# Two compressed-interaction layers with batch normalisation, summed over the embedding axis

A Trainium2 kernel in Tile, and a series of changes to it. Each change is traced through the code, then its result is given.

The first phase walks 128 tiles of 512 sites: VectorE multiplies field pairs, TensorE contracts them with symmetrised weights into PSUM, and ScalarE adds the bias and splits kept channels, stored to DRAM in `hs`, from direct ones. The second phase runs 64 values of `c` in four stages each: ScalarE puts the scaled kept channels into the two-slot `factors` pool, VectorE and GpSimd form products and sums of products, and TensorE accumulates a Strassen-like scheme into four `ps` banks. `combine` is a generator whose parts for one `c` are run by `next` calls spread over the following iterations. `queue` fixes the issue order on each engine through `tc.issue_after`, while Tile orders every read, write and slot reuse. The tail turns the gathered statistics into scale and shift, applies them to `d2` and stores that part of the output.

## The reference

~~~python
import numpy as np
import jax
import jax.numpy as jnp
def _softmax(x, axis=-1):
    return jax.nn.softmax(x, axis=axis)
def _gelu(x):
    return jax.nn.gelu(x, approximate=True)
def _silu(x):
    return jax.nn.silu(x)
def _sigmoid(x):
    return jax.nn.sigmoid(x)
def _layernorm(x, axis=-1, eps=1e-5):
    m = jnp.mean(x, axis=axis, keepdims=True)
    v = jnp.var(x, axis=axis, keepdims=True)
    return (x - m) / jnp.sqrt(v + eps)
def _scatter_add(tgt, idx, src, axis=0):
    return tgt.at[idx].add(src)
def _segment_sum(src, seg, n):
    return jax.ops.segment_sum(src, seg, n)
kernel_name = 'mk_rec_standalone_d1_rec_eca47e'
def setup_inputs(seed: int = 0):
    np.random.seed(seed)
    _w = jnp.asarray
    def _rec_inputs():
        import jax
        import jax.numpy as jnp
        _rk = jax.random.key(seed)
        r_x = -0.000520686 + 1.00062 * jax.random.normal(jax.random.fold_in(_rk, 1), (4096, 32, 16), jnp.float32)
        return r_x
    r_x = _rec_inputs()
    def _L0_rec_setup():
        import jax, jax.numpy as jnp
        import numpy as np
        EPS = 1e-05
        ROWS, FIELDS, EMB = (4096, 32, 16)
        def _batchnorm(h, gamma, beta):
            mean = jnp.mean(h, axis=(0, 2), keepdims=True)
            var = jnp.var(h, axis=(0, 2), keepdims=True)
            return (h - mean) * jax.lax.rsqrt(var + EPS) * gamma[None, :, None] + beta[None, :, None]
        def _cin_layer(out, x, W, b, gamma, beta):
            r, _, e = x.shape
            h = jnp.einsum('rne,rfe->rnfe', out, x).reshape(r, -1, e)
            h = jnp.einsum('rce,oc->roe', h, W) + b[None, :, None]
            return _batchnorm(h, gamma, beta)
        key = jax.random.key(seed)
        k = jax.random.split(key, 5)
        x = jax.random.normal(k[0], (ROWS, FIELDS, EMB), dtype=jnp.float32)
        W1 = jax.random.normal(k[1], (128, 1024), dtype=jnp.float32) * (1.0 / np.sqrt(1024))
        b1 = jax.random.normal(k[2], (128,), dtype=jnp.float32) * 0.01
        W2 = jax.random.normal(k[3], (128, 2048), dtype=jnp.float32) * (1.0 / np.sqrt(2048))
        b2 = jax.random.normal(k[4], (128,), dtype=jnp.float32) * 0.01
        g1 = jnp.ones((128,), jnp.float32)
        beta1 = jnp.zeros((128,), jnp.float32)
        g2 = jnp.ones((128,), jnp.float32)
        beta2 = jnp.zeros((128,), jnp.float32)
        return {'x': x, 'W1': W1, 'b1': b1, 'g1': g1, 'beta1': beta1, 'W2': W2, 'b2': b2, 'g2': g2, 'beta2': beta2}
    _L0_rec_all = _L0_rec_setup()
    _L0_rec_in = {k: v for k, v in _L0_rec_all.items() if k in ('W1', 'b1', 'g1', 'beta1', 'W2', 'b2', 'g2', 'beta2', )}
    del _L0_rec_all
    return {
        "r_x": r_x,
        "L0_rec_W1": _L0_rec_in["W1"],
        "L0_rec_b1": _L0_rec_in["b1"],
        "L0_rec_g1": _L0_rec_in["g1"],
        "L0_rec_beta1": _L0_rec_in["beta1"],
        "L0_rec_W2": _L0_rec_in["W2"],
        "L0_rec_b2": _L0_rec_in["b2"],
        "L0_rec_g2": _L0_rec_in["g2"],
        "L0_rec_beta2": _L0_rec_in["beta2"],
    }
def reference(r_x, L0_rec_W1, L0_rec_b1, L0_rec_g1, L0_rec_beta1, L0_rec_W2, L0_rec_b2, L0_rec_g2, L0_rec_beta2):
    import jax
    import jax.numpy as jnp
    def _L0_rec_ref(x, W1, b1, g1, beta1, W2, b2, g2, beta2):
        import jax, jax.numpy as jnp
        import numpy as np
        EPS = 1e-05
        ROWS, FIELDS, EMB = (4096, 32, 16)
        def _batchnorm(h, gamma, beta):
            mean = jnp.mean(h, axis=(0, 2), keepdims=True)
            var = jnp.var(h, axis=(0, 2), keepdims=True)
            return (h - mean) * jax.lax.rsqrt(var + EPS) * gamma[None, :, None] + beta[None, :, None]
        def _cin_layer(out, x, W, b, gamma, beta):
            r, _, e = x.shape
            h = jnp.einsum('rne,rfe->rnfe', out, x).reshape(r, -1, e)
            h = jnp.einsum('rce,oc->roe', h, W) + b[None, :, None]
            return _batchnorm(h, gamma, beta)
        h1 = _cin_layer(x, x, W1, b1, g1, beta1)
        out, direct1 = (h1[:, :64], h1[:, 64:])
        direct2 = _cin_layer(out, x, W2, b2, g2, beta2)
        agg = jnp.concatenate([direct1, direct2], axis=1)
        return agg.sum(axis=-1)
    y = _L0_rec_ref(r_x, L0_rec_W1, L0_rec_b1, L0_rec_g1, L0_rec_beta1, L0_rec_W2, L0_rec_b2, L0_rec_g2, L0_rec_beta2)
    return y
~~~

## The kernel

This version passes the check below.

~~~python
from contextlib import ExitStack, nullcontext
import concourse.bass as bass
import concourse.tile as tile
from concourse import mybir
from concourse._compat import with_exitstack
FP = mybir.dt.float32
AF = mybir.ActivationFunctionType
ALU = mybir.AluOpType
AX = mybir.AxisListType
P = 128
ROWS, FIELDS, EMB = 4096, 32, 16
SITES = ROWS * EMB
HALF = SITES // 2
T = 512
NC = HALF // T
NT = 2 * NC
RT = T // EMB
KEEP = 64
EPS = 1e-5
WRAP = 48
GROUP = 8
SG = 20
LAST = 4
STAGES = (3, 0, 1, 2)
DIFF = 16
BEGIN = 6
ENDING = 4
@with_exitstack
def tile_cin(ctx: ExitStack, tc: tile.TileContext, xa, xb, xr, w1, w1m, w2, bn, out):
    nc = tc.nc
    const = ctx.enter_context(tc.tile_pool(name="const", bufs=1))
    dram = ctx.enter_context(tc.tile_pool(name="dram", bufs=1, space=bass.MemoryType.DRAM))
    sums = ctx.enter_context(tc.tile_pool(name="sums", bufs=1))
    spool = ctx.enter_context(tc.tile_pool(name="spool", bufs=2))
    epool = ctx.enter_context(tc.tile_pool(name="epool", bufs=2))
    bpool = ctx.enter_context(tc.tile_pool(name="bpool", bufs=2))
    apool = ctx.enter_context(tc.tile_pool(name="apool", bufs=6))
    psum = ctx.enter_context(tc.tile_pool(name="psum", bufs=6, space=bass.MemoryType.PSUM))
    factors = ctx.enter_context(tc.tile_pool(name="factors", bufs=2, space=bass.MemoryType.PSUM))
    low, high = slice(0, KEEP), slice(KEEP, P)
    def load_bn():
        bn_sb = const.tile([P, 6], FP, tag="bn", name="bn_sb")
        nc.scalar.dma_start(bn_sb, bn)
        return bn_sb
    eps = const.tile([P, 1], FP, tag="eps", name="eps")
    nc.vector.memset(eps, EPS)
    nc.scalar.activation(const.tile([P, 1], FP, tag="sd", name="table"), eps, AF.Sqrt)
    class Stats:
        def __init__(self, name, tiles, more):
            self.name = name
            full, rest = divmod(tiles - LAST, SG)
            self.sizes = [SG] * full + [rest] * (rest > 0) + [LAST]
            n = len(self.sizes)
            self.groups = const.tile([P, n + more, 3], FP, tag=f"groups{name}", name=f"groups{name}")
            self.more = self.groups[:, n:]
            for g, size in enumerate(self.sizes):
                nc.vector.memset(self.groups[:, g, 0:1], float(size * T))
            self.group = self.at = 0
        def add(self, h):
            if self.at == 0:
                self.stats = spool.tile([P, SG, 6], FP, tag=f"stats{self.name}", name=f"stats{self.name}")
            nc.vector.bn_stats(self.stats[:, self.at, :], h)
            self.at += 1
            if self.at == self.sizes[self.group]:
                group = self.groups[:, self.group]
                nc.vector.bn_aggr(group[:, 1:3], self.stats[:, : self.at].rearrange("p a b -> p (a b)"))
                nc.vector.tensor_scalar(group[:, 2:3], group[:, 2:3], float(self.at * T), None, ALU.mult)
                self.at = 0
                self.group += 1
    class ScaleShift:
        def __init__(self, ss, rows, groups, gamma, beta, factor=1.0):
            self.groups = groups.rearrange("p a b -> p (a b)")[rows]
            self.gamma, self.beta, self.factor, self.ss = gamma[rows], beta[rows], factor, ss[rows]
            mv = const.tile([P, 2], FP, tag="mv", name="mv")
            columns = (const.tile([P, 1], FP, tag=tag, name=tag) for tag in ("sd", "ve", "mean", "r", "c", "rg"))
            self.mv = mv[rows]
            self.sd, self.half_ve, self.mean, self.r, self.c, self.rg = (column[rows] for column in columns)
            self.eps = eps[rows]
        def moments(self):
            return nc.vector.bn_aggr(self.mv, self.groups)
        def root(self):
            return nc.scalar.activation(self.sd, self.mv[:, 1:2], AF.Sqrt, bias=self.eps)
        def negatives(self):
            nc.vector.tensor_scalar(self.half_ve, self.mv[:, 1:2], EPS, -0.5, ALU.add, ALU.mult)
            return nc.vector.tensor_scalar(self.mean, self.mv[:, 0:1], -self.factor, None, ALU.mult)
        def inverse(self):
            nc.vector.reciprocal(self.r, self.sd)
            return nc.vector.tensor_scalar(self.c, self.r, self.r, self.half_ve, ALU.mult, ALU.mult)
        def scaled(self):
            return nc.scalar.activation(self.rg, self.r, AF.Identity, scale=self.gamma)
        def results(self):
            nc.vector.tensor_scalar(self.ss[:, 0:1], self.c, 1.5, self.rg, ALU.add, ALU.mult)
            return nc.vector.tensor_scalar(self.ss[:, 1:2], self.mean, self.ss[:, 0:1], self.beta, ALU.mult, ALU.add)
        def all(self):
            for step in (self.moments, self.root, self.negatives, self.inverse, self.scaled, self.results):
                step()
    def load_a(c, i):
        a = apool.tile([P, 2 * T], FP, tag="a", name="a")
        nc.sync.dma_start(a, hs[c][16 * i : 16 * (i + 1), :].unsqueeze(1).to_broadcast([16, 8, 2 * T]))
        return a
    def load_b(c):
        b = bpool.tile([P, 4, T], FP, tag="b", name="b")
        at = xb.offset + 2 * c * WRAP * T
        nc.sync.dma_start(b, bass.AP(xb.tensor, at, [[0, 16], [4 * T, 8], [1, 4 * T]]))
        return b
    def load_bx(c):
        bx = bpool.tile([P, 4, T], FP, tag="bx", name="bx")
        at = xb.offset + ((2 * c + 1) * WRAP + 2) * T
        nc.sync.dma_start(bx[:, 2:4], bass.AP(xb.tensor, at, [[0, 16], [4 * T, 8], [1, 2 * T]]))
        d = diffs[c // DIFF][c % DIFF * 8 : (c % DIFF + 1) * 8, :]
        to = bx[:, 0:2].rearrange("p q t -> p (q t)")
        nc.sync.dma_start(to, d.unsqueeze(0).to_broadcast([16, 8, 2 * T]))
        return bx
    def load_x(g, k):
        at = xb.offset + ((2 * DIFF * g + 1) * WRAP + 2 * k) * T
        nc.sync.dma_start(xs[:, k], bass.AP(xb.tensor, at, [[2 * WRAP * T, DIFF], [4 * T, 8], [1, 2 * T]]))
    def negate(part):
        x = xs[:, 0, part * T : (part + 1) * T]
        return nc.scalar.activation(x, x, AF.Identity, scale=-1.0)
    def difference(part):
        to = slice(part * T // 2, (part + 1) * T // 2)
        return nc.vector.tensor_reduce(xd[:, to], xs[:, :, to].rearrange("p k t -> p t k"), AX.X, ALU.add)
    def store_difference(g):
        return nc.scalar.dma_start(diffs[g], xd)
    EARLY = []
    for g in range(NC // DIFF):
        at = 14 + 24 * g
        EARLY += [(at + 2 * k, lambda g=g, k=k: load_x(g, k)) for k in range(2)]
        EARLY += [(at + 12 + 2 * k, lambda k=k: negate(k)) for k in range(2)]
        EARLY += [(at + 16 + 2 * k, lambda k=k: difference(k)) for k in range(4)]
        EARLY += [(at + 23, lambda g=g: store_difference(g))]
    early = []
    EARLY += [(75, lambda: early.append(load_b(0))), (83, lambda: early.append(load_bx(0)))]
    EARLY += [(91 + 8 * k, lambda i=i: early.append(load_a(0, i))) for k, i in enumerate(STAGES)]
    loads = []
    def loaded(c):
        if c == 0:
            b, bx, *a = early
        else:
            with tc.issue_after(loads[-1].ins):
                b, bx = load_b(c), load_bx(c)
                a = [load_a(c, i) for i in STAGES]
        return dict(zip(STAGES, a)), b, bx
    lasts = {}
    def queue(engine, make):
        with tc.issue_after(lasts[engine].ins) if engine in lasts else nullcontext():
            lasts[engine] = make()
        return lasts[engine]
    ones = epool.tile([P, T], FP, tag="ed", name="ones")
    nc.vector.memset(ones, 1.0)
    begun = factors.tile([P, T], FP, tag="f", name="begun")
    for _ in range(BEGIN):
        nc.tensor.matmul(begun, ones[:, :P], ones, start=True, stop=True)
    select = bpool.tile([KEEP, 4, 16, 8], FP, tag="b", name="select")
    nc.gpsimd.memset(select, 1.0)
    nc.gpsimd.affine_select(
        out=select,
        in_=select,
        pattern=[[-16, 4], [-1, 16], [0, 8]],
        compare_op=ALU.is_equal,
        fill=0.0,
        base=0,
        channel_multiplier=1,
    )
    spread = const.tile([KEEP, P], FP, tag="spread", name="spread")
    block = const.tile([KEEP, 4], FP, tag="block", name="block")
    hs = [dram.tile([KEEP, 2 * T], FP, tag=f"h{c}", name=f"h{c}") for c in range(NC)]
    diffs = [dram.tile([P, 2 * T], FP, tag=f"x{g}", name=f"x{g}") for g in range(NC // DIFF)]
    d1 = sums.tile([P, ROWS // 2], FP, tag="sum", name="d1")
    stats1 = Stats(1, NT - ENDING, 2 * ENDING)
    ss1 = const.tile([P, 2], FP, tag="ss1", name="ss1")
    with ExitStack() as one:
        lpool = one.enter_context(tc.tile_pool(name="lpool", bufs=4))
        rpool = one.enter_context(tc.tile_pool(name="rpool", bufs=1))
        opool = one.enter_context(tc.tile_pool(name="opool", bufs=2))
        kpool = one.enter_context(tc.tile_pool(name="kpool", bufs=3))
        xpool = one.enter_context(tc.tile_pool(name="xpool", bufs=1))
        zpool = one.enter_context(tc.tile_pool(name="zpool", bufs=4))
        wpool = one.enter_context(tc.tile_pool(name="wpool", bufs=1))
        xs = xpool.tile([P, 2, 2 * T], FP, tag="x", name="xs")
        xd = xpool.tile([P, 2 * T], FP, tag="xd", name="xd")
        def load_rem(g):
            r = rpool.tile([P, 2 * T], FP, tag="r", name="r")
            with tc.issue_after(loads[-1].ins) if loads else nullcontext():
                nc.sync.dma_start(r, bass.AP(xr.tensor, xr.offset + g * P * 2 * T, [[2 * T, P], [1, 2 * T]]))
            return r
        def load_main(t):
            a = lpool.tile([P, 2 * T], FP, tag="a", name="a")
            nc.sync.dma_start(
                a, bass.AP(xa.tensor, xa.offset + t * FIELDS * 2 * T, [[2 * T, FIELDS], [0, 4], [1, 2 * T]])
            )
            b = lpool.tile([P, 2 * T], FP, tag="b", name="b")
            at_b = bass.AP(xb.tensor, xb.offset + (t * WRAP + 2) * T, [[T, FIELDS], [4 * T, 4], [1, 2 * T]])
            loads.append(nc.sync.dma_start(b, at_b))
            return a, b
        w1_sb = wpool.tile([P, 6, P], FP, tag="w1", name="w1_sb")
        nc.scalar.dma_start(w1_sb, w1)
        w1m_sb = zpool.tile([P, 6, P], FP, tag="z", name="w1m_sb")
        nc.scalar.dma_start(w1m_sb, w1m)
        bn_sb = load_bn()
        w2_sb = const.tile([P, 16, P], FP, tag="w2", name="w2_sb")
        s_sb = const.tile([P, 4, 4, 2, KEEP], FP, tag="s", name="s_sb")
        neg_sb = const.tile([P, 2, 2, KEEP], FP, tag="neg", name="neg_sb")
        b1, g1, beta1, b2, g2, beta2 = (bn_sb[:, k : k + 1] for k in range(6))
        nc.gpsimd.tensor_tensor(w1_sb, w1_sb, w1m_sb, ALU.add)
        def combine_weights():
            w = w2_sb.rearrange("p (i j) o -> p i j o", j=4)
            a11, a21, a12, a22 = (w[:, :, j : j + 2, m] for j in (0, 2) for m in (low, high))
            s1, s2, s3, s4 = (s_sb[:, k] for k in range(4))
            minus = []
            for q in range(2):
                minus.append((neg_sb[:, q, 0], a21[:, STAGES[0], q], a11[:, STAGES[0], q], ALU.subtract))
                nc.vector.tensor_scalar(neg_sb[:, q, 1], a21[:, STAGES[0], q], -1.0, None, ALU.mult)
            for to, x, y, op in (
                (s1, a21, a22, ALU.add),
                (s2, s1, a11, ALU.subtract),
                (s3, a11, a21, ALU.subtract),
                (s4, a12, s2, ALU.subtract),
                *minus,
            ):
                nc.vector.tensor_tensor(to, x, y, op)
        pss = {}
        eds = {}
        late_evictions = []
        kept = {}
        def finish(t):
            c, half = divmod(t, 2)
            ps = pss.pop(t)
            to = slice(half * KEEP, (half + 1) * KEEP)
            if half == 0:
                eds[c] = epool.tile([P, T], FP, tag="ed", name="ed")
                kept[c] = kpool.tile([KEEP, 2 * T], FP, tag="h", name="kept")
            ed = eds[c]
            e = opool.tile([P, T], FP, tag="e", name="e")
            nc.scalar.activation(e, ps, AF.Identity, bias=b1)
            stats1.add(e)
            h = kept[c]
            nc.scalar.activation(h[:, half * T : (half + 1) * T], ps[:KEEP, :], AF.Identity, bias=b1[:KEEP])
            if half == 1:
                nc.scalar.dma_start(hs[c], kept.pop(c))
            done = nc.scalar.activation(ed[to, :], ps[KEEP:, :], AF.Identity, bias=b1[KEEP:])
            if half == 1:
                sum_direct(c)
            return done
        def sum_direct(c):
            return nc.vector.tensor_reduce(
                d1[:, c * RT : (c + 1) * RT],
                eds.pop(c).rearrange("p (r e) -> p r e", e=EMB),
                AX.X,
                ALU.add,
            )
        def leftovers(r):
            zr = rpool.tile([P, T], FP, tag="zr", name="zr")
            nc.vector.tensor_tensor(zr, r[:, :T], r[:, T:], ALU.mult)
            return zr
        def add_leftovers(t, zr):
            for k in range(4):
                rows = slice(32 * k, 32 * (k + 1))
                ended = t == k == 0
                nc.tensor.matmul(
                    pss[t + k], w1_sb[rows, 4 + t % GROUP // 4, :], zr[rows, :], start=not ended, stop=ended
                )
        def multiply_main(z, a, b, k):
            n = k.stop - k.start
            return nc.vector.tensor_tensor(
                z[:, k],
                a.rearrange("p (a t) -> p a t", a=2)[:, k].unsqueeze(2).to_broadcast([P, n, 2, T]),
                b.rearrange("p (b t) -> p b t", b=2).unsqueeze(1).to_broadcast([P, n, 2, T]),
                ALU.mult,
            )
        ending = NT - ENDING
        main = [load_main(0)]
        r = load_rem(0)
        for t in range(NT - ENDING):
            s = t % GROUP
            if s == 4 and t + 4 < NT:
                r = load_rem(t // GROUP + 1)
            if t + 1 < NT:
                main.append(load_main(t + 1))
            if s == 0 and t > 0:
                zr = leftovers(r)
            z = zpool.tile([P, 2, 2, T], FP, tag="z", name="z")
            for k in (slice(0, 1), slice(1, 2)) if t == 0 else (slice(0, 2),):
                product = multiply_main(z, *main[0], k)
            main.pop(0)
            if t == 0:
                with tc.issue_after(product.ins):
                    zr = leftovers(r)
            if s % 4 == 0:
                for k in range(4):
                    pss[t + k] = psum.tile([P, T], FP, tag="ps", name="ps")
            if s % 4 == 0 and t > 0:
                add_leftovers(t, zr)
            for m in range(4):
                nc.tensor.matmul(
                    pss[t], w1_sb[:, m, :], z[:, m // 2, m % 2, :], start=(t == m == 0), stop=(t > 0 and m == 3)
                )
            if t == 0:
                add_leftovers(t, zr)
            if t > 0 and t < ending - 1:
                evicted = finish(t - 1)
            if t == 20:
                combine_weights()
                b1_swapped = const.tile([P, 1], FP, tag="b1s", name="b1_swapped")
                for x, y in ((low, high), (high, low)):
                    nc.vector.tensor_copy(b1_swapped[x], b1[y])
            if t == 0:
                continue
            with tc.issue_after(loads[-1].ins), tc.issue_after(product.ins), tc.issue_after(evicted.ins):
                if t == 12:
                    nc.vector.tensor_reduce(spread, select.rearrange("k i n f -> k (n f) i"), AX.X, ALU.max)
                if t == 14:
                    nc.vector.tensor_reduce(block, select.rearrange("k i n f -> k i (n f)"), AX.X, ALU.max)
                if t == 6:
                    nc.sync.dma_start(w2_sb, w2)
                for at, load in EARLY:
                    if t == at:
                        load()
        half_of = (low, high)
        def matmul(ps, w, z, start, stop):
            queue("pe", lambda: nc.tensor.matmul(ps, w, z, start=start, stop=stop))
        def add_halves(banks, zs, direct, ks, begun, ended):
            for m in range(4):
                for k in ks:
                    matmul(
                        banks[k][half_of[(k + direct) % 2]],
                        w1_sb[:, m, half_of[direct]],
                        zs[k][:, m // 2, m % 2, :],
                        m == 0 and not begun,
                        m == 3 and ended,
                    )
        def add_leftovers_halves(banks, zr, direct, begun):
            for k in range(ENDING):
                rows = slice(32 * k, 32 * (k + 1))
                to = banks[k][half_of[(k + direct) % 2]]
                matmul(to, w1_sb[rows, 5, half_of[direct]], zr[rows, :], k not in begun, k in begun)
        zs = []
        for k in range(ENDING):
            if k + 1 < ENDING:
                main.append(load_main(ending + k + 1))
            zs.append(zpool.tile([P, 2, 2, T], FP, tag="z", name="z"))
            queue("dve", lambda: multiply_main(zs[k], *main.pop(0), slice(0, 2)))
        with tc.issue_after(lasts["dve"].ins):
            for t in (ending - 2, ending - 1):
                evicted = finish(t)
        banks = [psum.tile([P, T], FP, tag="ps", name="ps") for _ in range(ENDING)]
        add_leftovers_halves(banks, zr, 0, ())
        for c in range(NC - ENDING // 2, NC):
            ks = tuple(2 * c + half - ending for half in range(2))
            add_halves(banks, zs, 0, ks, True, True)
            h = kpool.tile([KEEP, 2 * T], FP, tag="h", name="kept")
            for half, k in enumerate(ks):
                at = half_of[half]
                to = h[:, half * T : (half + 1) * T]
                bias = (b1, b1_swapped)[half][at]
                with tc.issue_after(evicted.ins):
                    queue("act", lambda: nc.scalar.activation(to, banks[k][at], AF.Identity, bias=bias))
                stats = stats1.more[low, 2 * k : 2 * k + 2].rearrange("p a b -> p (a b)")
                queue("dve", lambda: nc.vector.bn_stats(stats, to))
            nc.scalar.dma_start(hs[c], h)
        kept_ss = ScaleShift(ss1, low, stats1.groups, g1, beta1)
        queue("dve", kept_ss.moments)
        queue("act", kept_ss.root)
        queue("dve", kept_ss.negatives)
        queue("dve", kept_ss.inverse)
        queue("act", kept_ss.scaled)
        queue("dve", kept_ss.results)
        blocks = const.tile([KEEP, 4, 2], FP, tag="blocks", name="blocks")
        queue(
            "dve",
            lambda: nc.vector.tensor_tensor(
                blocks,
                block.unsqueeze(2).to_broadcast([KEEP, 4, 2]),
                ss1[low, 0:2].unsqueeze(1).to_broadcast([KEEP, 4, 2]),
                ALU.mult,
            ),
        )
        keep_ps = factors.tile([P, 4, 2], FP, tag="f", name="keep_ps")
        keep = const.tile([P, 4, 2], FP, tag="keep", name="keep")
        for c in range(NC - ENDING // 2, NC):
            eds[c] = epool.tile([P, T], FP, tag="ed", name="ed")
            ks = tuple(2 * c + half - ending for half in range(2))
            if c < NC - 1:
                add_halves(banks, zs, 1, ks, False, False)
                add_leftovers_halves(banks, zr, 1, ks)
                matmul(keep_ps, spread, blocks, True, True)
                queue("dve", lambda: nc.vector.tensor_copy(keep, keep_ps))
            else:
                add_halves(banks, zs, 1, ks, True, True)
            for half, k in enumerate(ks):
                at = half_of[1 - half]
                bias = (b1, b1_swapped)[half][at]
                to = eds[c][half_of[half]]
                def evict(to=to, at=at, bias=bias, k=k):
                    return nc.scalar.activation(to, banks[k][at], AF.Identity, bias=bias)
                if c < NC - 1:
                    queue("act", evict)
                else:
                    late_evictions.append(evict)
    direct = const.tile([P, 2], FP, tag="direct", name="direct")
    def direct_factors():
        for half in range(2):
            for k, factor in enumerate((1.0, float(EMB))):
                to = direct[half * KEEP : (half + 1) * KEEP, k : k + 1]
                last = nc.scalar.activation(to, ss1[high, k : k + 1], AF.Identity, scale=factor)
        return last
    def scale_direct(part):
        d = d1[:, part * T : (part + 1) * T]
        return nc.scalar.activation(d, d, AF.Identity, scale=direct[:, 0:1], bias=direct[:, 1:2])
    def write_direct():
        for half in range(2):
            nc.sync.dma_start(
                out[:KEEP, half * (ROWS // 2) : (half + 1) * (ROWS // 2)],
                d1[half * KEEP : (half + 1) * KEEP, :],
            )
    z2pool = ctx.enter_context(tc.tile_pool(name="z2pool", bufs=3))
    tpool = ctx.enter_context(tc.tile_pool(name="tpool", bufs=2))
    upool = ctx.enter_context(tc.tile_pool(name="upool", bufs=3))
    cpool = ctx.enter_context(tc.tile_pool(name="cpool", bufs=1))
    d2 = sums.tile([P, 2, NC, RT], FP, tag="sum2", name="d2")
    MOST = NC - 2
    groups_x = const.tile([P, 5, 3], FP, tag="groupsx", name="groups_x")
    groups2 = const.tile([P, 2, 5, 3], FP, tag="groups2", name="groups2")
    for group in (groups_x, groups2[:, 0]):
        nc.vector.memset(group[:, 0, 0:1], float(MOST * T))
    groups_of = (groups_x, groups2[:, 0])
    squares = const.tile([P, 2, MOST], FP, tag="squares", name="squares")
    totals = const.tile([P, 2, 4], FP, tag="totals", name="totals")
    first = const.tile([P, 2, 6], FP, tag="first", name="first")
    center = const.tile([P, 2, 1], FP, tag="center", name="center")
    moments = const.tile([P, 2, 4], FP, tag="moments", name="moments")
    unread = cpool.tile([P, T], mybir.dt.bfloat16, tag="unread", name="unread")
    def find_center():
        for s in range(2):
            done = nc.vector.bn_aggr(moments[:, s, 0:2], first[:, s])
        return done
    def add_square(c, s, e):
        return nc.scalar.activation(
            unread, e[:, s], AF.Square, bias=center[:, s], accum_out=squares[:, s, c : c + 1]
        )
    def sum_up(to, source, scale=1.0):
        return nc.scalar.activation(
            unread[:, : source.shape[-1]], source, AF.Identity, scale=scale, accum_out=to
        )
    def add_total(g, s):
        d = d2[:, s, 16 * g : min(16 * (g + 1), MOST)].rearrange("p c r -> p (c r)")
        return sum_up(totals[:, s, g : g + 1], d)
    def most(s):
        n = MOST * T
        mean, total, off, square = (moments[:, s, k : k + 1] for k in range(4))
        group = groups_of[s][:, 0]
        yield lambda: sum_up(total, totals[:, s], scale=1.0 / n)
        yield lambda: sum_up(square, squares[:, s])
        yield lambda: nc.scalar.activation(group[:, 1:2], total, AF.Identity)
        yield lambda: nc.scalar.activation(off, total, AF.Square, bias=center[:, s])
        yield lambda: nc.scalar.activation(group[:, 2:3], off, AF.Identity, scale=float(-n), bias=square)
    def swap_group(which):
        for x, y in ((low, high), (high, low)):
            last = nc.scalar.activation(groups2[x, 1, which], groups_x[y, which], AF.Identity)
        return last
    beta2_emb = const.tile([P, 1], FP, tag="beta2e", name="beta2_emb")
    nc.scalar.activation(beta2_emb, beta2, AF.Identity, scale=float(EMB))
    b2_swapped = const.tile([P, 1], FP, tag="b2s", name="b2_swapped")
    for x, y in ((low, high), (high, low)):
        nc.vector.tensor_copy(b2_swapped[x], b2[y])
    direct_stats = const.tile([P, ENDING // 2, 6], FP, tag="dstats", name="direct_stats")
    direct_ss = ScaleShift(ss1, high, stats1.groups, g1, beta1)
    def stats_direct(k):
        for half, rows in enumerate((low, high)):
            to = stats1.more[high, 4 * k + 2 * half : 4 * k + 2 * half + 2].rearrange("p a b -> p (a b)")
            source = direct_stats[rows, k]
            sums_left.append(lambda to=to, source=source: nc.scalar.activation(to, source, AF.Identity))
        return nc.vector.bn_stats(direct_stats[:, k], eds[NC - ENDING // 2 + k])
    def moments_direct():
        direct_ss.moments()
        sums_left.append(direct_ss.root)
        return direct_ss.negatives()
    def inverse_direct():
        sums_left.append(direct_ss.scaled)
        return direct_ss.inverse()
    idle = [lambda k=k: stats_direct(k) for k in range(ENDING // 2)]
    idle += [lambda c=c: sum_direct(c) for c in range(NC - ENDING // 2, NC)]
    idle += [moments_direct, inverse_direct, direct_ss.results]
    def dve(make):
        return queue("dve", make)
    def act(to, source, **scale_bias):
        return queue("act", lambda: nc.scalar.activation(to, source, AF.Identity, **scale_bias))
    def add(to, x, y):
        return dve(lambda: nc.vector.tensor_tensor(to, x, y, ALU.add))
    def multiply(z, a, b):
        a = a.unsqueeze(1).unsqueeze(1).to_broadcast([P, 2, 2, T])
        dve(lambda: nc.vector.tensor_tensor(z, a, b.rearrange("p (k q) t -> p k q t", k=2), ALU.mult))
    def multiply_part(z, a, b, q):
        a = a.unsqueeze(1).to_broadcast([P, 2, T])
        dve(lambda: nc.vector.tensor_tensor(z[:, :, q], a, b.rearrange("p (k q) t -> p k q t", k=2)[:, :, q], ALU.mult))
    def factor(a, i, half):
        f = factors.tile([P, T], FP, tag="f", name="f")
        act(f, a[:, half * T : (half + 1) * T], scale=keep[:, i, 0:1], bias=keep[:, i, 1:2])
        return f
    def weights(i, q):
        w = [w2_sb[:, 4 * i + j, m] for j in (q, 2 + q) for m in (low, high)]
        return w + [s_sb[:, k, i, q, :] for k in range(4)]
    class Sums:
        def __init__(self):
            banks = [psum.tile([P, T], FP, tag="ps", name=name) for name in ("x21", "x62", "x34", "x57")]
            x21, x62, x34, x57 = self.banks = banks
            self.of = {
                0: x21[low], 1: x21[high], 6: x62[low], 2: x62[high], 3: x34[low], 4: x34[high], 5: x57[low], 7: x57[high]
            }
            self.started = set()
        def matmul(self, x, w, b, stop=False):
            start = x not in self.started
            self.started.add(x)
            queue("pe", lambda: nc.tensor.matmul(self.of[x], w, b, start=start, stop=stop))
    def sum_first(z):
        t2 = tpool.tile([P, 2, T], FP, tag="t2", name="t2")
        queue("pool", lambda: nc.gpsimd.tensor_tensor(t2[:, 0], z[:, 1, 0], z[:, 0, 0], ALU.add))
        return t2
    def sum_rest(z, b11, t2):
        t14 = upool.tile([P, 2, 2, T], FP, tag="t14", name="t14")
        add(t2[:, 1], z[:, 1, 1], b11)
        twice = t2.unsqueeze(1).to_broadcast([P, 2, 2, T])
        queue("pool", lambda: nc.gpsimd.tensor_tensor(t14, z[:, 2:4], twice, ALU.subtract))
        return t2, t14
    class Stage:
        def __init__(self, sums_, i, z, t, ends):
            self.sums, self.ends = sums_, ends
            self.w = [weights(i, q) for q in range(2)]
            self.b11, self.t3, self.b22, self.b21 = ([z[:, k, q] for q in range(2)] for k in range(4))
            if t is not None:
                t2, t14 = t
                self.t2, self.t1, self.t4 = ([x[:, q] for q in range(2)] for x in (t2, t14[:, 0], t14[:, 1]))
        def one(self, x, k, b, q):
            self.sums.matmul(x, self.w[q][k], b[q], self.ends and q == 1)
        def ordinary(self):
            for q in range(2):
                a11, a21, a12, a22, s1, s2, s3, s4 = self.w[q]
                minus_s3, minus_a21 = (neg_sb[:, q, k] for k in range(2))
                for x, u, y, v in ((3, s4, 2, a11), (5, s1, 4, a21)):
                    self.sums.matmul(x, u, self.b22[q])
                    self.sums.matmul(y, v, self.b11[q])
                for x, u, y, v in ((3, minus_s3, 2, a12), (5, minus_a21, 4, a22)):
                    self.sums.matmul(x, u, self.t3[q])
                    self.sums.matmul(y, v, self.b21[q])
        def x2(self):
            for q, x in ((1, 0), (0, 2)):
                self.sums.matmul(x, self.w[q][2], self.b21[q], self.ends)
        def x31(self):
            for q in range(2):
                self.one(3, 7, self.b22, q)
                self.one(1, 0, self.b11, q)
        def x67(self):
            for q in range(2):
                self.one(6, 5, self.t2, q)
                self.one(7, 6, self.t3, q)
        def x54(self):
            for q in range(2):
                self.one(5, 4, self.t1, q)
                self.one(4, 3, self.t4, q)
    def combine(c, sums_):
        x21, x62, x34, x57 = sums_.banks
        both = cpool.tile([P, T], FP, tag="both", name="both")
        act(both[low], x21[high])
        act(both[high], x21[high], bias=b2_swapped[high])
        e = cpool.tile([P, 2, T], FP, tag="e", name="e")
        act(e[high, 0], x21[low])
        yield
        add(both, both, x62)
        yield
        u2 = cpool.tile([P, T], FP, tag="u2", name="u2")
        act(u2[low], both[low], bias=b2[low])
        act(u2[high], both[low], bias=b2_swapped[low])
        yield
        u3 = cpool.tile([P, T], FP, tag="u3", name="u3")
        add(u3, u2, x57)
        yield
        act(e[low, 0], u3[high])
        act(x57[high], both[high])
        yield
        add(e[:, 1], u3, x34)
        yield
        if 0 < c < MOST:
            queue("act", lambda: add_square(c, 1, e))
        yield
        add(e[:, 0], e[:, 0], x57)
        yield
        if c == 0:
            for s in range(2):
                dve(lambda: nc.vector.bn_stats(first[:, s], e[:, s]))
            dve(find_center)
            for s in range(2):
                act(center[:, s], moments[:, s, 0:1], scale=-1.0)
        if c < MOST:
            for s in range(2 if c == 0 else 1):
                queue("act", lambda: add_square(c, s, e))
        else:
            at = slice(1 + 2 * (c - MOST), 3 + 2 * (c - MOST))
            for s in range(2):
                stats = groups_of[s][:, at].rearrange("p a b -> p (a b)")
                dve(lambda: nc.vector.bn_stats(stats, e[:, s]))
                if s == 0:
                    queue("act", lambda: swap_group(at))
        yield
        dve(
            lambda: nc.vector.tensor_reduce(
                d2[:, :, c, :], e.rearrange("p s (r e) -> p s r e", e=EMB), AX.X, ALU.add
            )
        )
        if c % 16 == 15 or c == MOST - 1:
            sums_left.extend(lambda s=s: add_total(c // 16, s) for s in range(2))
        if c == MOST - 1:
            for s in range(2):
                sums_left.extend(most(s))
            sums_left.append(lambda: swap_group(slice(0, 1)))
        yield
    sums_left = late_evictions
    steps, steps_before = iter(()), iter(())
    waiting = None
    following = loaded(0)
    f1 = factor(following[0][STAGES[0]], STAGES[0], 0)
    for c in range(NC):
        raw, b, bx = following
        sums_ = Sums()
        for k, i in enumerate(STAGES):
            z = z2pool.tile([P, 4, 2, T], FP, tag="zz", name="zz")
            t = None
            if c == k == 0:
                f2 = factor(raw[i], i, 1)
                for q in range(2):
                    multiply_part(z[:, 0::3], f1, b, q)
                    multiply_part(z[:, 1:3], f2, bx, q)
            else:
                multiply(z[:, 0::3], f1, b)
                if k == 1:
                    next(steps, None)
                f2 = factor(raw[i], i, 1)
                b11 = factors.tile([P, T], FP, tag="f", name="b11")
                act(b11, z[:, 0, 1])
                if k == 1:
                    next(steps, None)
                multiply(z[:, 1:3], f2, bx)
                t2 = sum_first(z)
            next(steps_before if k == 0 else steps, None)
            if k == 3 and idle:
                dve(idle.pop(0))
            if c > 0 or k > 0:
                t = sum_rest(z, b11, t2)
            if k < 3:
                f1 = factor(raw[STAGES[k + 1]], STAGES[k + 1], 0)
            elif c + 1 < NC:
                following = loaded(c + 1)
                f1 = factor(following[0][STAGES[0]], STAGES[0], 0)
            next(steps, None)
            for _ in range(min(len(sums_left), 4 if c == NC - 1 else 1)):
                queue("act", sums_left.pop(0))
            stage = Stage(sums_, i, z, t, k == 3)
            if waiting:
                waiting.x54()
            if c == k == 0:
                stage.ordinary()
            else:
                stage.x2()
                stage.x31()
                stage.x67()
            if c > 0 or k > 0:
                waiting = stage
            if c == 9 and k == 2:
                queue("act", direct_factors)
            if 10 <= c < 14 and k == 2:
                queue("act", lambda: scale_direct(c - 10))
            if c == 15 and k == 2:
                with tc.issue_after(loads[-1].ins):
                    write_direct()
        steps, steps_before = combine(c, sums_), steps
    waiting.x54()
    assert not sums_left and not idle
    next(steps_before)
    for _ in range(9):
        next(steps)
    ss2 = const.tile([P, 2], FP, tag="ss2", name="ss2")
    ScaleShift(ss2, slice(0, P), groups2.rearrange("p s g k -> p (s g) k"), g2, beta2_emb, float(EMB)).all()
    swapped = const.tile([P, 2], FP, tag="swapped", name="swapped")
    dx, dy = (d2[:, s].rearrange("p c r -> p (c r)") for s in range(2))
    part = ROWS // 4
    def write(engine, d, k, places):
        for half, m, first in places:
            at = first + k * part
            to = out[KEEP + m * KEEP : KEEP + (m + 1) * KEEP, at : at + part]
            engine.dma_start(to, d[half, k * part : (k + 1) * part])
    def scale(d, k, ss):
        d = d[:, k * part : (k + 1) * part]
        dve(lambda: nc.vector.tensor_scalar(d, d, ss[:, 0:1], ss[:, 1:2], ALU.mult, ALU.add))
    in_x = ((low, 1, ROWS // 2), (high, 0, 0))
    in_y = ((high, 1, 0), (low, 0, ROWS // 2))
    scale(dy, 0, ss2)
    write(nc.sync, dy, 0, in_y)
    act(swapped[low], ss2[high])
    act(swapped[high], ss2[low])
    act(dx[:, :part], dx[:, :part], scale=swapped[:, 0:1], bias=swapped[:, 1:2])
    write(nc.scalar, dx, 0, in_x)
    with tc.issue_after(lasts["dve"].ins):
        next(steps)
    scale(dy, 1, ss2)
    write(nc.sync, dy, 1, in_y)
    scale(dx, 1, swapped)
    write(nc.scalar, dx, 1, in_x)
def kernel(**inputs):
    import numpy as np
    import concourse.bacc as bacc
    from concourse.bass_utils import run_bass_kernel_spmd
    x = np.asarray(inputs["r_x"])
    w1 = np.asarray(inputs["L0_rec_W1"])
    w2 = np.asarray(inputs["L0_rec_W2"])
    xt = x.transpose(1, 0, 2).reshape(FIELDS, 2, NC, T).transpose(2, 1, 0, 3).reshape(NT, FIELDS, T)
    n = np.arange(FIELDS)
    xa = np.stack([xt, xt[:, (n + 2) % FIELDS]], axis=2)
    xb = xt[:, np.arange(WRAP) % FIELDS]
    xr = np.stack([xt[:, :16], xt[:, 16:]], axis=2).reshape(NT // GROUP, GROUP // 4, 4, 16, 2, T)
    xr = xr.transpose(0, 2, 1, 3, 4, 5).reshape(NT // GROUP, P, 2, T)
    w1nf = w1.reshape(P, FIELDS, FIELDS)
    w1t = np.zeros((P, 6, P), w1.dtype)
    w1m = np.zeros((P, 6, P), w1.dtype)
    for a in range(2):
        for b in range(2):
            for g in range(4):
                i, j = (n + 2 * a) % FIELDS, (n + 4 * g + 2 + b) % FIELDS
                w1t[4 * n + g, 2 * a + b] = w1nf[:, i, j].T
                if (i != j).all():
                    w1m[4 * n + g, 2 * a + b] = w1nf[:, j, i].T
    lo = np.arange(16)
    for q in range(4):
        for u in range(2):
            w1t[32 * q + 16 * u + lo, 4 + u] = w1nf[:, lo, lo + 16].T
            w1m[32 * q + 16 * u + lo, 4 + u] = w1nf[:, lo + 16, lo].T
    w2t = np.ascontiguousarray(w2.reshape(P, 4, 16, 8, 4).transpose(2, 3, 1, 4, 0)).reshape(P, 16, P)
    bn = np.stack(
        [np.asarray(inputs[f"L0_rec_{k}"]) for k in ("b1", "g1", "beta1", "b2", "g2", "beta2")], axis=1
    )
    nc = bacc.Bacc("TRN2", target_bir_lowering=False, num_devices=1)
    arrays, args = {}, []
    for name, a in (("xa", xa), ("xb", xb), ("xr", xr), ("w1", w1t), ("w1m", w1m), ("w2", w2t), ("bn", bn)):
        a = np.ascontiguousarray(a)
        arrays[f"in_{name}"] = a
        args.append(
            nc.dram_tensor(f"in_{name}", a.shape, mybir.dt.from_np(a.dtype), kind="ExternalInput").ap()
        )
    out = nc.dram_tensor("out", (KEEP + P, ROWS), FP, kind="ExternalOutput").ap()
    with tile.TileContext(nc) as tc:
        tile_cin(tc, *args, out)
    r = run_bass_kernel_spmd(nc, [arrays], core_ids=[0])
    return np.ascontiguousarray(r.results[0]["out"].T)
~~~

## The check

Each version is built for the chip and then run in the instruction-level simulator with its race detector on. The run must end, and the outputs must be finite and agree with the reference within bounds. A version can fail by a data race (a PSUM bank conflict among them), a semaphore race, a deadlock, NaN or inf, wrong values, a read of memory that it has not written, or a refusal by the build. The simulator fills memory that was never written with NaN and refuses most reads of bytes that still belong to an earlier tile. Tile gives a tile its slot at its first write; tiles of one tag take their slots in the order in which the code first writes them, while other ready work may be reordered; a deadlock over slots is found when the kernel is built.

## Change 1, to the kernel above

~~~diff
--- before.py
+++ after.py
@@ -517,7 +517,7 @@
         queue("pool", lambda: nc.gpsimd.tensor_tensor(t2[:, 0], z[:, 1, 0], z[:, 0, 0], ALU.add))
         return t2
     def sum_rest(z, b11, t2):
-        t14 = upool.tile([P, 2, 2, T], FP, tag="t14", name="t14")
+        t14 = tpool.tile([P, 2, 2, T], FP, tag="t14", name="t14")
         add(t2[:, 1], z[:, 1, 1], b11)
         twice = t2.unsqueeze(1).to_broadcast([P, 2, 2, T])
         queue("pool", lambda: nc.gpsimd.tensor_tensor(t14, z[:, 2:4], twice, ALU.subtract))
~~~

The `t14` tile in `sum_rest` is now taken from `tpool`, with two slots per tag, instead of `upool`, with three, and `upool` stays open with no tiles. Two things are to be checked: whether the `t14` of two stages back is released by its `x54` without waiting on the new `t14`, and whether the build accepts `upool` without any tile.

`t14` is written by one GpSimd subtract per stage after the very first and read only as `self.t1` and `self.t4`, in the four matmuls of `x54`. Each of these stages ends with `waiting = stage`, and the next one calls `waiting.x54()` ahead of its own `x2`, `x31` and `x67`. The code order is therefore t14(s), t14(s+1), x54(s), t14(s+2), and with two slots t14(s+2) needs x54(s) alone.

The last bank wait in front of x54(s) comes at `k == 0`: four of the six `ps` slots belong to the previous `c`, and `x57` takes the slot freed by `add(both, both, x62)`. That step runs at `k == 1`, before the `t14` of `k == 2`. Nothing x54(s) depends on touches t14(s+2), so the wait ends.

`upool` is still entered with `bufs=3`, but slots belong to tags and are taken at a first write. It has no tag, so it holds no slot and no instruction waits on it. `t14` now takes 2 × 8 KiB in `tpool`, under a tag separate from `t2`.

Verdict: it passes the check.

Result: the version passed the check.

## Change 2, on top of change 1

~~~diff
--- before.py
+++ after.py
@@ -33,6 +33,7 @@
     sums = ctx.enter_context(tc.tile_pool(name="sums", bufs=1))
     spool = ctx.enter_context(tc.tile_pool(name="spool", bufs=2))
     epool = ctx.enter_context(tc.tile_pool(name="epool", bufs=2))
+    xpool = ctx.enter_context(tc.tile_pool(name="xpool", bufs=1))
     bpool = ctx.enter_context(tc.tile_pool(name="bpool", bufs=2))
     apool = ctx.enter_context(tc.tile_pool(name="apool", bufs=6))
     psum = ctx.enter_context(tc.tile_pool(name="psum", bufs=6, space=bass.MemoryType.PSUM))
@@ -111,6 +112,8 @@
         to = bx[:, 0:2].rearrange("p q t -> p (q t)")
         nc.sync.dma_start(to, d.unsqueeze(0).to_broadcast([16, 8, 2 * T]))
         return bx
+    xs = xpool.tile([P, 2, 2 * T], FP, tag="x", name="xs")
+    xd = xpool.tile([P, 2 * T], FP, tag="xd", name="xd")
     def load_x(g, k):
         at = xb.offset + ((2 * DIFF * g + 1) * WRAP + 2 * k) * T
         nc.sync.dma_start(xs[:, k], bass.AP(xb.tensor, at, [[2 * WRAP * T, DIFF], [4 * T, 8], [1, 2 * T]]))
@@ -122,20 +125,16 @@
         return nc.vector.tensor_reduce(xd[:, to], xs[:, :, to].rearrange("p k t -> p t k"), AX.X, ALU.add)
     def store_difference(g):
         return nc.scalar.dma_start(diffs[g], xd)
-    EARLY = []
-    for g in range(NC // DIFF):
-        at = 14 + 24 * g
-        EARLY += [(at + 2 * k, lambda g=g, k=k: load_x(g, k)) for k in range(2)]
-        EARLY += [(at + 12 + 2 * k, lambda k=k: negate(k)) for k in range(2)]
-        EARLY += [(at + 16 + 2 * k, lambda k=k: difference(k)) for k in range(4)]
-        EARLY += [(at + 23, lambda g=g: store_difference(g))]
+    EARLY = [(12, lambda: load_x(0, 1)), (16, lambda: load_x(0, 0)), (41, lambda: store_difference(0))]
+    EARLY += [(30 + 2 * k, lambda k=k: negate(k)) for k in range(2)]
+    EARLY += [(34 + 2 * k, lambda k=k: difference(k)) for k in range(4)]
+    EARLY += [(72, lambda: load_b(0)), (80, lambda: load_bx(0))]
+    EARLY += [(88 + 8 * k, lambda i=i: load_a(0, i)) for k, i in enumerate(STAGES)]
     early = []
-    EARLY += [(75, lambda: early.append(load_b(0))), (83, lambda: early.append(load_bx(0)))]
-    EARLY += [(91 + 8 * k, lambda i=i: early.append(load_a(0, i))) for k, i in enumerate(STAGES)]
     loads = []
     def loaded(c):
         if c == 0:
-            b, bx, *a = early
+            b, bx, *a = early[-6:]
         else:
             with tc.issue_after(loads[-1].ins):
                 b, bx = load_b(c), load_bx(c)
@@ -174,11 +173,8 @@
         rpool = one.enter_context(tc.tile_pool(name="rpool", bufs=1))
         opool = one.enter_context(tc.tile_pool(name="opool", bufs=2))
         kpool = one.enter_context(tc.tile_pool(name="kpool", bufs=3))
-        xpool = one.enter_context(tc.tile_pool(name="xpool", bufs=1))
         zpool = one.enter_context(tc.tile_pool(name="zpool", bufs=4))
         wpool = one.enter_context(tc.tile_pool(name="wpool", bufs=1))
-        xs = xpool.tile([P, 2, 2 * T], FP, tag="x", name="xs")
-        xd = xpool.tile([P, 2 * T], FP, tag="xd", name="xd")
         def load_rem(g):
             r = rpool.tile([P, 2 * T], FP, tag="r", name="r")
             with tc.issue_after(loads[-1].ins) if loads else nullcontext():
@@ -315,7 +311,7 @@
                     nc.sync.dma_start(w2_sb, w2)
                 for at, load in EARLY:
                     if t == at:
-                        load()
+                        early.append(load())
         half_of = (low, high)
         def matmul(ps, w, z, start, stop):
             queue("pe", lambda: nc.tensor.matmul(ps, w, z, start=start, stop=stop))
@@ -415,7 +411,6 @@
             )
     z2pool = ctx.enter_context(tc.tile_pool(name="z2pool", bufs=3))
     tpool = ctx.enter_context(tc.tile_pool(name="tpool", bufs=2))
-    upool = ctx.enter_context(tc.tile_pool(name="upool", bufs=3))
     cpool = ctx.enter_context(tc.tile_pool(name="cpool", bufs=1))
     d2 = sums.tile([P, 2, NC, RT], FP, tag="sum2", name="d2")
     MOST = NC - 2
@@ -621,6 +616,18 @@
     for c in range(NC):
         raw, b, bx = following
         sums_ = Sums()
+        g = c // DIFF + 1
+        if g < NC // DIFF:
+            if c % DIFF == 2:
+                with tc.issue_after(loads[-1].ins):
+                    for k in range(2):
+                        load_x(g, k)
+            if c % DIFF == 4:
+                for k in range(2):
+                    queue("act", lambda: negate(k))
+                idle += [lambda k=k: difference(k) for k in range(4)]
+            if c % DIFF == 13:
+                queue("act", lambda: store_difference(g))
         for k, i in enumerate(STAGES):
             z = z2pool.tile([P, 4, 2, T], FP, tag="zz", name="zz")
             t = None
~~~

`xs` and `xd` move to an outer `xpool`, `upool` goes, and the differences for groups after the first are computed inside the second layer's loop. Two things are to be checked: whether all four `difference` steps leave `idle` before `store_difference(g)`, and that before `load_bx` reads `diffs[g]`, and whether `early[-6:]` holds `b`, `bx` and the four `a` tiles.

`idle` starts with 2 + 2 + 3 = 7 entries and loses one per `c`, at `k == 3`. At `c == 4` three remain and the four `difference` entries for group 1 are added behind them, so these are popped at `c` 7, 8, 9 and 10. For groups 2 and 3 `idle` is empty by `c` 20 and 36, and the pops fall at 20 to 23 and 36 to 39. `store_difference(g)` stands at `c % DIFF == 13`, that is at 13, 29 and 45. `load_bx` first reads `diffs[g]` in `loaded(c + 1)` at `c` 15, 31 and 47. Tile follows accesses in this code order, so `xd` is complete before each store and each store lands before its load.

`early.append(load())` now keeps every return value. Sorted by `t`, nine come first: two `load_x` at 12 and 16, two `negate`, four `difference`, and the store at 41. Then follow `load_b` at 72, `load_bx` at 80 and four `load_a` at 88, 96, 104 and 112, in `STAGES` order. All lie below the 124 trips, so `early[-6:]` is exactly `b, bx, *a`.

Verdict: it passes the check.

Result: the version passed the check.

## Change 3, on top of change 2

~~~diff
--- before.py
+++ after.py
@@ -682,7 +682,7 @@
     waiting.x54()
     assert not sums_left and not idle
     next(steps_before)
-    for _ in range(9):
+    for _ in range(8):
         next(steps)
     ss2 = const.tile([P, 2], FP, tag="ss2", name="ss2")
     ScaleShift(ss2, slice(0, P), groups2.rearrange("p s g k -> p (s g) k"), g2, beta2_emb, float(EMB)).all()
~~~

The tail after the main loop now advances the last `combine` generator eight times instead of nine before `ScaleShift` runs. Two things are to be checked: whether the last `c` has put its `bn_stats` and `swap_group` results in `groups_x` and `groups2` before `ScaleShift` reads `groups2`, and whether the later `next(steps)` writes the last `c` of `d2` before `scale(dy, 1, ss2)`.

In the version it starts from, `combine` yields ten times, and its ninth part holds `bn_stats` and `swap_group` for `c >= MOST`, with `MOST` = 62. Each generator before the last gets nine calls as `steps` and one as `steps_before`. The last generator, for `c` = 63, gets nothing from the loop, so `range(8)` ends it after `add(e[:, 0], e[:, 0], x57)`. For `c` = 63 the slice `at` is 3 to 5, so `groups2[:, 0, 3:5]` lacks its `bn_stats` and `groups2[:, 1, 3:5]` its `swap_group`. That is 12 of 30 words per partition. `ScaleShift(...).all()` begins with `moments`, whose `bn_aggr` reads all of `groups2`. The read takes words that nothing has written, and on a chip the scale and shift would be wrong too.

The later `next(steps)` then runs the ninth part, not the tenth, so `d2[:, :, 63]` is never reduced and `scale(dy, 1, ss2)` would read it unwritten. That instruction also reads `ss2`, which derives from `moments`, so the fault in `groups2` is met first.

Verdict: it reads memory that it has not written, or goes out of bounds.

Result: the version read memory that it had not written, or went out of bounds.

~~~text
RuntimeError: Attempt to read data for sbuf tensor groups2_2812 (id: 717) accessed memory that's partially uninitialized
~~~

## Change 4, to the kernel above

~~~diff
--- before.py
+++ after.py
@@ -621,6 +621,18 @@
     for c in range(NC):
         raw, b, bx = following
         sums_ = Sums()
+        g = c // DIFF + 1
+        if g < NC // DIFF:
+            if c % DIFF == 2:
+                with tc.issue_after(loads[-1].ins):
+                    for k in range(2):
+                        load_x(g, k)
+            if c % DIFF == 4:
+                for k in range(2):
+                    queue("act", lambda: negate(k))
+                idle += [lambda k=k: difference(k) for k in range(4)]
+            if c % DIFF == 13:
+                queue("act", lambda: store_difference(g))
         for k, i in enumerate(STAGES):
             z = z2pool.tile([P, 4, 2, T], FP, tag="zz", name="zz")
             t = None
@@ -675,7 +687,7 @@
     waiting.x54()
     assert not sums_left and not idle
     next(steps_before)
-    for _ in range(9):
+    for _ in range(8):
         next(steps)
     ss2 = const.tile([P, 2], FP, tag="ss2", name="ss2")
     ScaleShift(ss2, slice(0, P), groups2.rearrange("p s g k -> p (s g) k"), g2, beta2_emb, float(EMB)).all()
~~~

The second layer's loop gains calls that load, negate, difference and store groups after the first, and the tail advances the last `combine` eight times instead of nine. Two things are to be checked: whether `xs` and `xd` still own their bytes after `one` has closed `xpool`, and whether the last `c` has its statistics in `groups2` before `ScaleShift` reads it.

`xs` comes from the `xpool` inside `one`, which closes before `z2pool` and `tpool` open on the freed bytes. Stacked in order of opening, `lpool` 32, `rpool` 6, `opool` 4 and `kpool` 12 KiB put `xs` at 54 to 62 KiB, while `z2pool` takes 0 to 48 and `tpool` 48 to 56. The added calls use `xs` until the `difference` popped at `c == 39`, and a tile's release depends on all its accessors. `tpool` overlaps the released `xpool` at 54 to 56, and by default every tile of such a pool waits for all of the released pool's users, so each `t2` waits for `xs`. The first one is written at `c == 0`, `k == 1`.

`add(t2[:, 1], z[:, 1, 1], b11)` waits with it, and `multiply` of `k == 2` stands behind it. Both `factors` slots stay with `b11` of `k == 1` and `f1` of `k == 2`, so ACT stops at `f2` of `k == 2`. `negate` is queued behind that `f2`, each `difference` behind that add. `xs` is never released, and the circle closes.

Eight tail steps also leave the ninth part of `combine(63)`, its statistics, unrun before `ScaleShift`. That matters only when the kernel executes, and the build already stops.

Verdict: it deadlocks.

Result: the version deadlocked.

~~~text
DeadlockException: Deadlock detected!
Tile b_3110 (needed by I-3111, InstDMACopy from kernel.py::104) is waiting for a slot of tag 'b' (without tag= or offset=, a tile's tag is its name) of pool 'bpool' (bufs=2); all of that tag's slots are held by b_1737, b_2963.
Tile bx_3112 (needed by I-3113, InstDMACopy from kernel.py::109) is waiting for a slot of tag 'bx' (without tag= or offset=, a tile's tag is its name) of pool 'bpool' (bufs=2); all of that tag's slots are held by bx_1902, bx_2965.
Tile a_3115 (needed by I-3116, InstDMACopy from kernel.py::99) is waiting for a slot of tag 'a' (without tag= or offset=, a tile's tag is its name) of pool 'apool' (bufs=6); all of that tag's slots are held by a_2389, a_2549, a_2968, a_2970, a_2972, a_2974.
[cut]
~~~

## Change 5, on top of change 2

~~~diff
--- before.py
+++ after.py
@@ -507,12 +507,10 @@
             start = x not in self.started
             self.started.add(x)
             queue("pe", lambda: nc.tensor.matmul(self.of[x], w, b, start=start, stop=stop))
-    def sum_first(z):
+    def sum_products(z, b11):
         t2 = tpool.tile([P, 2, T], FP, tag="t2", name="t2")
+        t14 = tpool.tile([P, 2, 2, T], FP, tag="t14", name="t14")
         queue("pool", lambda: nc.gpsimd.tensor_tensor(t2[:, 0], z[:, 1, 0], z[:, 0, 0], ALU.add))
-        return t2
-    def sum_rest(z, b11, t2):
-        t14 = tpool.tile([P, 2, 2, T], FP, tag="t14", name="t14")
         add(t2[:, 1], z[:, 1, 1], b11)
         twice = t2.unsqueeze(1).to_broadcast([P, 2, 2, T])
         queue("pool", lambda: nc.gpsimd.tensor_tensor(t14, z[:, 2:4], twice, ALU.subtract))
@@ -573,10 +571,6 @@
         act(x57[high], both[high])
         yield
         add(e[:, 1], u3, x34)
-        yield
-        if 0 < c < MOST:
-            queue("act", lambda: add_square(c, 1, e))
-        yield
         add(e[:, 0], e[:, 0], x57)
         yield
         if c == 0:
@@ -595,6 +589,9 @@
                 dve(lambda: nc.vector.bn_stats(stats, e[:, s]))
                 if s == 0:
                     queue("act", lambda: swap_group(at))
+        yield
+        if c < MOST:
+            queue("act", lambda: add_square(c, 1, e))
         yield
         dve(
             lambda: nc.vector.tensor_reduce(
@@ -646,12 +643,13 @@
                 if k == 1:
                     next(steps, None)
                 multiply(z[:, 1:3], f2, bx)
-                t2 = sum_first(z)
-            next(steps_before if k == 0 else steps, None)
-            if k == 3 and idle:
+                t = sum_products(z, b11)
+            if k == 0:
+                next(steps_before, None)
+            elif k < 3:
+                next(steps, None)
+            elif idle:
                 dve(idle.pop(0))
-            if c > 0 or k > 0:
-                t = sum_rest(z, b11, t2)
             if k < 3:
                 f1 = factor(raw[STAGES[k + 1]], STAGES[k + 1], 0)
             elif c + 1 < NC:
@@ -682,7 +680,7 @@
     waiting.x54()
     assert not sums_left and not idle
     next(steps_before)
-    for _ in range(9):
+    for _ in range(8):
         next(steps)
     ss2 = const.tile([P, 2], FP, tag="ss2", name="ss2")
     ScaleShift(ss2, slice(0, P), groups2.rearrange("p s g k -> p (s g) k"), g2, beta2_emb, float(EMB)).all()
~~~

`sum_products` replaces `sum_first` and `sum_rest`, `combine` loses a step and calls `add_square(c, 1, e)` later, and the `range(2 if c == 0 else 1)` loop stays. Two things are to be checked: whether `squares[:, 1, 0:1]` holds one sum of squares after both `c == 0` calls, and whether the `next` calls match the yields of `combine`.

For `c == 0` part seven of `combine` sets `center` and calls `add_square` for `s` 0 and 1, and part eight calls `add_square(c, 1, e)` again. So `squares[:, 1, 0:1]` is the `accum_out` of two activations. `squares` has no memset and unwritten memory holds NaN. If `accum_out` added to the stored word, every column would be NaN in the kernel above; if it carried over between instructions, `most` would sum running totals. Each activation therefore stores its own sum. Between the two, nothing writes `e[:, 1]`, last written in part six, or `center[:, 1]`, so the second store repeats the first value. Columns 1 to 61 get one call per `s`.

`combine` yields nine times: five parts, both adds, the statistics, the second square, the `d2` reduction. `steps` advances 1, 4, 2 and 1 times at `k` 0 to 3, eight in all, and `steps_before` once. The tail's eight calls reach past the statistics of `c` = 63, and the later `next(steps)` performs its `d2` reduction before `scale(dy, 1, ss2)`.

Verdict: it passes the check.

Result: the version passed the check.
